# A change to a kernel

A Trainium2 kernel in raw Bass. Each change is traced through the code before it is run; then its result is given, and at the end why.

## The inputs

From the reference program:

~~~python
kernel_name = 'mk_macaron_d1_jaxref_r8_b676f5'
~~~

The reference program's inputs, by name, type and shape:

~~~text
L0_attn_x: float32 [8, 1024, 128]
L0_attn_W_q: float32 [512, 128]
L0_attn_W_k: float32 [512, 128]
L0_attn_W_v: float32 [128, 128]
L0_attn_W_alpha_w: float32 [512, 128]
L0_attn_W_alpha_b: float32 [512]
L0_attn_W_o: float32 [128, 128]
L0_ffn_q_node_w: float32 [15, 128]
L0_ffn_q_node_b: float32 [15]
L0_ffn_q_w1: float32 [16, 128, 64]
L0_ffn_q_b1: float32 [16, 64]
L0_ffn_q_w2: float32 [16, 64, 128]
L0_ffn_q_b2: float32 [16, 128]
L0_ffn_k_node_w: float32 [15, 128]
L0_ffn_k_node_b: float32 [15]
L0_ffn_k_w1: float32 [16, 128, 64]
L0_ffn_k_b1: float32 [16, 64]
L0_ffn_k_w2: float32 [16, 64, 128]
L0_ffn_k_b2: float32 [16, 128]
L0_ffn_v_node_w: float32 [15, 128]
L0_ffn_v_node_b: float32 [15]
L0_ffn_v_w1: float32 [16, 128, 64]
L0_ffn_v_b1: float32 [16, 64]
L0_ffn_v_w2: float32 [16, 64, 128]
L0_ffn_v_b2: float32 [16, 128]
~~~

## The kernel

This version passes the check below. Parts that the changes do not touch are left out, as marked.

~~~python
from contextlib import ExitStack
import concourse.bass as bass
from concourse import mybir
P = 128
D = 128
S = 1024
NB = 8
GB = 4
NG = NB // GB
TB = S // P
NT = GB * TB
NF = 3
NL = 16
FL = NF * NL
HID = 64
NN = NL - 1
SLOTS = -(-(NT + NL - 1) // 4) * 4
QUADS = SLOTS // 4
WCOL = 196
H = 8
DH = 64
HD = H * DH
GH = GB * H
LN_EPS = 1e-5
EPS = 1e-8
ATT_SCALE = 1.0 / float(D) ** 0.5
MIX_SCALE = 1.0 / float(DH) ** 0.5
# ... lines 28 to 34 left out
AX_X = mybir.AxisListType.X
C_ID = 0
C_NEGL = C_ID + P
C_RST = C_NEGL + P
C_THR = C_RST + FL * NT
# ... lines 40 to 42 left out
C_SEL = C_F16 + NF
C_END = C_SEL + GH
class Queue:
    def __init__(self, name, sem):
        self.name, self.sem, self.count, self.items, self.seen = name, sem, 0, [], {}
    def wait(self, *tokens):
        for t in tokens:
            if t is None:
                continue
            if isinstance(t, list):
                self.wait(*t)
                continue
            sem, value = t
            if self.seen.get(sem.name, 0) < value:
                self.seen[sem.name] = value
                self.items.append(lambda e, s=sem, v=value: e.wait_ge(s, v))
    def do(self, fn, *waits):
        self.wait(*waits)
        self.count += 1
        self.items.append(lambda e, f=fn, s=self.sem: f(e).then_inc(s, 1))
        return (self.sem, self.count)
    def quiet(self, fn, *waits):
        self.wait(*waits)
        self.items.append(lambda e, f=fn: f(e))
    def dma(self, fn, flow, *waits):
        self.wait(*waits)
        sem, value = flow.step()
        self.items.append(lambda e, f=fn, s=sem: f(e).then_inc(s, 16))
        return (sem, value)
class Flow:
    def __init__(self, sems):
        self.sems, self.n = sems, 0
    def step(self):
        k = self.n
        self.n += 1
        return self.sems[k % len(self.sems)], 16 * (k // len(self.sems) + 1)
class Slot:
    def __init__(self, ap):
        self.ap, self.free = ap, []
class Ring:
    def __init__(self, slots):
        self.slots, self.n = slots, 0
    def take(self):
        s = self.slots[self.n % len(self.slots)]
        self.n += 1
        return s
def build_kernel(nc, io):
    ctx = ExitStack()
    def sb(name, shape, dt):
        return ctx.enter_context(nc.sbuf_tensor(name, shape, dt))
    def sem(name):
        return ctx.enter_context(nc.semaphore(name))
    def flow(name, n):
        return Flow([sem(f"{name}{i}") for i in range(n)])
    PE = Queue("tensor", sem("s_pe"))
    AC = Queue("scalar", sem("s_act"))
    VE = Queue("vector", sem("s_dve"))
    PO = Queue("gpsimd", sem("s_pool"))
    SP = Queue("sync", sem("s_sp"))
    pairs = [ctx.enter_context(nc.psum_tensor(f"pair{i}", [P, 2, 512], F32)) for i in range(2)]
    singles = [ctx.enter_context(nc.psum_tensor(f"one{i}", [P, 512], F32)) for i in range(4)]
    pair_ring = Ring([Slot(t) for t in pairs])
    bank_ring = Ring([Slot(t) for t in singles])
# ... lines 106 to 112 stand in the diff
    nodew = sb("nodew", [P, NF * NN], F32)
    nodeb = sb("nodeb", [P, NF * NN], F32)
    wq_h = sb("wq_h", [P, 3 * HD], F32R)
    wq_l = sb("wq_l", [P, 3 * HD], F32R)
    wv_h = sb("wv_h", [P, D], F32R)
    wv_l = sb("wv_l", [P, D], F32R)
    wo = sb("wo", [P, D], F32)
    ab_h = sb("ab_h", [1, HD], F32R)
    ab_l = sb("ab_l", [1, HD], F32R)
    one_r = sb("one_r", [1, P], F32R)
    def cc(c, n):
        c = c if c < C_RST else c - FL * NT
        return cst[:, c:c + n]
    ident = cc(C_ID, P)
    X = sb("X", [P, NB * TB, D], F32)
    x_tok = [None] * (NB * TB)
    XH = sb("XH", [P, NT, D], F32)
    xh_free = []
    scr = sb("scr", [P, FL * NT], F32)
    oh = sb("oh", [P, FL * NT], BF16)
    cum = sb("cum", [P, FL * NT], BF16)
    pl = sb("pl", [P, NT * NF, 14], BF16)
# ... lines 135 to 141 stand in the diff
    xq_ring = Ring([Slot(sb(f"xq{i}", [P, 4, D], F32)) for i in range(3)])
    w_ring = Ring([Slot(sb(f"wl{i}", [P, 4, WCOL], F32)) for i in range(3)])
# ... lines 144 to 163 stand in the diff
    wu_free = []
    wu = [sb(f"wu{i}", [2 * GH, S], F32R) for i in range(2)]
    uv_ring = Ring([Slot(sb(f"uv{i}", [P, S], F32)) for i in range(2)])
    yh_ring = Ring([Slot(sb(f"yh{i}", [P, S], F32)) for i in range(1)])
    ysum = Slot(sb("ysum", [P, S], F32))
    seq_slots = [uv_ring.slots[0], uv_ring.slots[1], yh_ring.slots[0], ysum]
# ... lines 170 to 242 stand in the diff
        a = VE.do(lambda e: e.tensor_tensor(w, w, ve, ALU.mult), a)
        a = VE.do(lambda e: e.tensor_scalar(w, w, -0.5, 1.5, ALU.mult, ALU.add), a)
        a = VE.do(lambda e: e.tensor_tensor(r0, r0, w, ALU.mult), a)
        VE.wait(*free)
        for j, i in enumerate(tiles):
            t = VE.do(lambda e, j=j, i=i: e.tensor_scalar(dst[j], X[:, i, :], mv_t[:, j, 0:1], rs_t[:, j:j + 1],
                                                          ALU.subtract, ALU.mult), a)
# ... lines 250 to 277 stand in the diff
            s = VE.do(lambda e, dst=dst, score=score, nbc=nbc: e.tensor_tensor(
                dst, score.ap[:, 0:360].rearrange("p (t n) -> p t n", n=45), nbc, ALU.add), s)
            score.free = [s]
            yield 6.0
        n45 = NT * 45
        a = VE.do(lambda e: e.tensor_scalar(scr[:, 0:n45], scr[:, 0:n45], 0.0, None, ALU.is_ge), s)
        bits = scr[:, 0:n45].rearrange("p (m n) -> p m n", n=NN)
        V = VE.do
        a1 = V(lambda e: e.tensor_copy(pl[:, :, 1], bits[:, :, 0]), a)
# ... lines 287 to 295 left out
            prev = pl[:, :, off:off + 2 * n]
            off += 2 * n
        ohv = oh[:].rearrange("p (f l two i) -> p f l two i", f=NF, two=2, i=NT)
        p4 = prev.rearrange("p (i f) l -> p f l i", f=NF)
        b4 = bits[:, :, 7:15].rearrange("p (i f) l -> p f l i", f=NF)
# ... lines 301 to 310 stand in the diff
        big = scr[:].rearrange("p (c i) -> p c i", i=NT)
        thr = cc(C_THR, NT).unsqueeze(1).to_broadcast([P, FL, NT])
        t = V(lambda e: e.tensor_tensor(big, nn.unsqueeze(2).to_broadcast([P, FL, NT]), thr, ALU.is_gt), t, a)
        t = V(lambda e: e.reduce_sum(m, big, AX_X), t)
        t = V(lambda e: e.tensor_tensor_scan(ci, cc(C_RST16, FL), m, 0.0, ALU.mult, ALU.add), t)
# ... lines 316 to 324 left out
        for f in FORDER:
            bank = bank_ring.take()
            sl_ = slice(f * NL * NT, (f + 1) * NL * NT)
# ... lines 328 to 332 left out
                                                                   ALU.add), r, t)
            bank.free = [r]
            r = V(lambda e, w=w, sl_=sl_: e.tensor_tensor(w, w, oh[:, sl_].rearrange("p (l i) -> p l i", i=NT), ALU.mult), r)
            r = V(lambda e, w=w: e.reduce_sum(posf[:], w.rearrange("p l i -> p i l"), AX_X), r)
            r = V(lambda e, f=f: e.tensor_copy(pos[g][:, f, :], posf[:]), r)
# ... lines 338 to 372 stand in the diff
            x.free = [a]
            xt = xt_ring.take()
            fn = lambda e: e.tensor_copy(xt.ap[:].rearrange("p a b -> p (a b)"), bank.ap[:])
# ... lines 376 to 384 stand in the diff
                                                  start=True, stop=True), tx, tw[j], bank.free)
            xt.free = [a]
            hid = hid_ring.take()
            for j in range(4):
                b1 = w.ap[0:HID, j, HID + D:HID + D + 1]
                if k % 2:
                    b = VE.do(lambda e, j=j, b1=b1: e.tensor_scalar(hid.ap[0:HID, j, :], bank.ap[0:HID, j * P:(j + 1) * P],
                                                                    b1, 0.0, ALU.add, ALU.max), a, hid.free)
                else:
                    b = AC.do(lambda e, j=j, b1=b1: e.activation(hid.ap[0:HID, j, :], bank.ap[0:HID, j * P:(j + 1) * P],
                                                                 ACT.Relu, bias=b1), a, hid.free)
            bank.free = [b]
            st[k] = (hid, b, w, tw)
        def second(k):
            hid, th, w, tw = st.pop(k)
            f, u = todo[k]
            bank = bank_ring.take()
            for j in range(4):
                a = PE.do(lambda e, j=j: e.matmul(bank.ap[:, j * D:(j + 1) * D], hid.ap[:, j, :],
                                                  w.ap[0:HID + 1, j, HID:HID + D], start=True, stop=True), th, bank.free)
            hid.free = [a]
            w.free = [a]
            yo = yo_ring.take()
            fn = lambda e: e.tensor_copy(yo.ap[:].rearrange("p a b -> p (a b)"), bank.ap[:])
            fa = lambda e: e.copy(yo.ap[:].rearrange("p a b -> p (a b)"), bank.ap[:])
            a = AC.do(fa, a, yo.free) if k % 2 else VE.do(fn, a, yo.free)
# ... lines 411 to 553 stand in the diff
                tl = VE.do(lambda e, bank=bank: e.tensor_tensor(mt_l.ap[:], bank.ap[:], mt_h.ap[:].bitcast(F32), ALU.subtract),
# ... lines 555 to 561 stand in the diff
                a = VE.do(lambda e, bank=bank, vd=vd: e.tensor_scalar(vd, bank.ap[:], 0.0, 2.0 * EPS, ALU.is_ge, ALU.mult),
                          a, vt.free)
                a = VE.do(lambda e, bank=bank, vd=vd: e.scalar_tensor_tensor(vd, vd, -EPS, bank.ap[:], ALU.add, ALU.add), a)
                bank.free = [a]
                v_made = a
                yield 4.0
                for j in range(4):
                    r = slice(j * P, (j + 1) * P)
                    i = hb * 4 + j
                    col = slice(b * H, (b + 1) * H)
                    bk = []
                    for n in range(3):
# ... lines 574 to 582 left out
                        if n == 2:
                            PE.do(lambda e, bank=bank: e.matmul(bank.ap[:], one_r[:], ab_h[:], start=False, stop=False))
                            al = PE.do(lambda e, bank=bank: e.matmul(bank.ap[:], one_r[:], ab_l[:], start=False, stop=True))
                        if n == 0:
                            q0 = sp_ring.take()
                            q1 = AC.do(lambda e, bank=bank, q0=q0: e.mul(q0.ap[:], bank.ap[:], MIX_SCALE), a, q0.free)
# ... lines 589 to 600 stand in the diff
                    x = AC.do(lambda e, s=s: e.activation(s.ap[:], s.ap[:], ACT.Ln, bias=1.0), x)
                    x = VE.do(lambda e, s=s, bk=bk: e.scalar_tensor_tensor(s.ap[:], bk[2].ap[:], 0.0, s.ap[:], ALU.max, ALU.add),
                              x)
                    bk[2].free = [x]
# ... lines 605 to 610 left out
        for src, dst, sc in ((tok_a, sa, -1.0), (tok_b, sbb, 1.0)):
# ... lines 612 to 621 left out
        V = VE.do
# ... lines 623 to 636 left out
        VE.wait(*wu_free)
        for w, src in ((wu[0], sa), (wu[1], sbb)):
            h_ = V(lambda e, w=w, src=src: e.tensor_copy(w[0:GH, :], src[:]), a, b_)
            l_ = V(lambda e, w=w, src=src: e.tensor_tensor(w[GH:2 * GH, :], src[:], w[0:GH, :].bitcast(F32), ALU.subtract), h_)
        for s_ in seq_slots:
            s_.free = [l_]
        yield 9.0
# ... lines 644 to 665 stand in the diff
                    yh.free = [n_]
                yield 3.3
            for q in range(2):
                bank = bank_ring.take()
# ... lines 670 to 673 left out
                t0 = g * NT + b * TB + q * 4
                xv = X[:, t0:t0 + 4, :].rearrange("p a b -> p (a b)")
                t = V(lambda e, xv=xv, bank=bank: e.tensor_tensor(xv, xv, bank.ap[:], ALU.add), a)
                bank.free = [t]
                for j in range(4):
# ... lines 679 to 685 stand in the diff
                               ("mixer", mixer(g) if layer == 0 else ())):
                while name in held:
                    yield None
# ... lines 689 to 695 stand in the diff
        r = run[0]
        try:
            cost = next(r[1])
            r[0] = r[0] + cost if cost is not None else run[1][0] + 0.01
        except StopIteration:
            run.remove(r)
    SP.wait(done[-1])
# ... lines 703 to 713 left out
def constants():
# ... lines 715 to 718 left out
    rst = np.ones((FL, NT))
# ... lines 720 to 730 left out
def kernel(**inputs):
# ... lines 732 to 755 left out
    io = {}
    for k, v in arrays.items():
        io[k] = nc.dram_tensor(f"in_{k}", v.shape, mybir.dt.from_np(v.dtype), kind="ExternalInput").ap()
    io["out"] = nc.dram_tensor("out_x", (NB, S, D), F32, kind="ExternalOutput").ap()
# ... lines 760 to 762 left out
~~~

## The check

Each version is built for the chip and then run in the instruction-level simulator with its race detector on. The run must end, and the outputs must be finite and agree with the reference within bounds. A version can fail by a data race, a semaphore race, a deadlock, NaN or inf, wrong values, a read of memory that it has not written, or a refusal by the build. The simulator fills memory that was never written with NaN and refuses most reads of bytes that still belong to an earlier tile.

## Change 1, to the kernel above

~~~diff
--- before.py
+++ after.py
@@ -106,7 +106,6 @@
     xs = {(g, f): nc.dram_tensor(f"xs{g}{f}", [SLOTS * P, D], F32, kind="Internal").ap() for g in range(NG) for f in range(NF)}
     ys = {(g, f): nc.dram_tensor(f"ys{g}{f}", [SLOTS * P, D], F32, kind="Internal").ap() for g in range(NG) for f in range(NF)}
     cst = sb("cst", [P, C_END - FL * NT], F32)
-    rst = sb("rst", [P, FL * NT], BF16)
     negl = sb("negl", [P, P], BF16)
     ones = sb("ones", [P, P], BF16)
     sel = sb("sel", [2 * GH, GH], F32R)
@@ -135,7 +134,7 @@
     stats = sb("stats", [P, TB, 6], F32)
     mv = sb("mv", [P, TB, 2], F32)
     rstd = sb("rstd", [P, 3 * TB], F32)
-    sm = sb("sm", [P, 8, FL], F32)
+    sm = sb("sm", [P, 6, FL], F32)
     posf = sb("posf", [P, NT], F32)
     pos = [sb(f"pos{g}", [P, NF, NT], I32) for g in range(NG)]
     leaf = [sb(f"leaf{g}", [SLOTS, NF], I32) for g in range(NG)]
@@ -144,20 +143,19 @@
     xt_ring = Ring([Slot(sb(f"xt{i}", [P, 4, P], F32)) for i in range(2)])
     hid_ring = Ring([Slot(sb(f"hid{i}", [HID + 1, 4, P], F32)) for i in range(2)])
     yo_ring = Ring([Slot(sb(f"yo{i}", [P, 4, D], F32)) for i in range(2)])
-    raw_ring = Ring([Slot(sb(f"raw{i}", [P, D], F32)) for i in range(6)])
+    raw_ring = Ring([Slot(sb(f"raw{i}", [P, D], F32)) for i in range(5)])
     v_ring = Ring([Slot(sb(f"v{i}", [P, TB, D], F32)) for i in range(2)])
-    qk = {(n, p): Slot(sb(f"{n}{p}", [P, S], F32R)) for n in "qk" for p in "hl"}
-    pr_ring = Ring([Slot(sb(f"pr{i}", [P, S], F32)) for i in range(1)])
+    k_ring = Ring([Slot((sb(f"kh{i}", [P, S], F32R), sb(f"kl{i}", [P, S], F32R))) for i in range(2)])
+    q_ring = Ring([Slot((sb(f"qh{i}", [P, P], F32R), sb(f"ql{i}", [P, P], F32R))) for i in range(2)])
+    pr_ring = Ring([Slot(sb(f"pr{i}", [P, S], F32)) for i in range(2)])
     pt_ring = Ring([Slot(sb(f"pt{i}", [P, 4, P], F32)) for i in range(3)])
     st_ring = Ring([Slot(sb(f"st{i}", [P, 4], F32)) for i in range(4)])
     mt_h = Slot(sb("mt_h", [P, 512], F32R))
     mt_l = Slot(sb("mt_l", [P, 512], F32R))
-    xm = Slot(sb("xm", [P, 4, D], F32))
     m_st = sb("m_st", [P, 4, 6], F32)
     m_mv = sb("m_mv", [P, 4, 2], F32)
     m_rs = sb("m_rs", [P, 12], F32)
-    pr_b = Slot(sb("pr_b", [P, HD], F32))
-    sp_ring = Ring([Slot(sb(f"sp{i}", [P, HD], F32)) for i in range(2)])
+    sp_ring = Ring([Slot(sb(f"sp{i}", [P, HD], F32)) for i in range(3)])
     tok_a = Slot(sb("tok_a", [P, TB, GH], F32))
     tok_b = Slot(sb("tok_b", [P, TB, GH], F32))
     vt = Slot(sb("vt", [P, GB, S], F32))
@@ -170,73 +168,75 @@
     sa, sbb, smx, sl = (s.ap[0:GH] for s in seq_slots)
     f_in = flow("f_in", 1)
     f_const = flow("f_const", 1)
-    f_zero = flow("f_zero", 1)
     f_out = flow("f_out", 1)
     f_xq = flow("f_xq", 3)
     f_w = [flow(f"f_w{j}_", 3) for j in range(4)]
     f_y = flow("f_y", 2)
     f_sc = {(g, f): flow(f"f_sc{g}{f}", 1) for g in range(NG) for f in range(NF)}
-    f_raw = flow("f_raw", 6)
-    f_v = flow("f_v", 2)
+    f_raw = flow("f_raw", 5)
+    f_v = [flow(f"f_v{i}_", 1) for i in range(2)]
     def setup():
-        xq0 = xq_ring.slots[0].ap
-        v0 = v_ring.slots[0].ap.rearrange("p t d -> p (t d)")
-        v1 = v_ring.slots[1].ap.rearrange("p t d -> p (t d)")
-        for c0, n, dst in ((0, C_RST, 0), (C_THR, C_END - C_THR, C_RST)):
-            c = SP.dma(lambda e, c0=c0, n=n, dst=dst: e.dma_start(cst[:, dst:dst + n], io["cst"][:, c0:c0 + n]), f_const)
-        c = SP.dma(lambda e: e.dma_start(nodew[:], io["nodew"]), f_const)
-        c = SP.dma(lambda e: e.dma_start(nodeb[:], io["nodeb"].partition_broadcast(P)), f_const)
+        c = SP.dma(lambda e: e.dma_start(cst[:, 0:C_RST], io["cst"][:, 0:C_RST]), f_const)
+        c = SP.dma(lambda e: e.dma_start(cst[:, C_RST:C_END - FL * NT], io["cst"][:, C_THR:C_END]), f_const)
         xv = io["x"].rearrange("b (t p) d -> p (b t) d", p=P)
         for b in range(NB):
             t = SP.dma(lambda e, b=b: e.dma_start(X[:, b * TB:(b + 1) * TB, :], xv[:, b * TB:(b + 1) * TB, :]), in_flows[b])
             for i in range(TB):
                 x_tok[b * TB + i] = [t]
             if b == 0:
-                c = SP.dma(lambda e: e.dma_start(scr[:], io["cst"][:, C_RST:C_THR]), f_const)
-                c = SP.dma(lambda e: e.dma_start(wo[:], io["wo"]), f_const)
-                c = SP.dma(lambda e: e.dma_start(xq0[:, 0, :], io["wv"]), f_const)
-                c = SP.dma(lambda e: e.dma_start(xq0[0:1, 1:4, :].rearrange("p a b -> p (a b)")[:, 0:384],
-                                                 io["alpha_b"][:, 0:384]), f_const)
-                c = SP.dma(lambda e: e.dma_start(xq_ring.slots[1].ap[0:1, 0, :], io["alpha_b"][:, 384:512]), f_const)
-                c = SP.dma(lambda e: e.dma_start(v0, io["wqka"][:, 0:1024]), f_const)
-                c = SP.dma(lambda e: e.dma_start(v1[:, 0:512], io["wqka"][:, 1024:1536]), f_const)
-        t0 = VE.do(lambda e: e.memset(uv_ring.slots[0].ap[:], 0.0))
+                c = SP.dma(lambda e: e.dma_start(nodew[:], io["nodew"]), f_const)
+                c = SP.dma(lambda e: e.dma_start(nodeb[:], io["nodeb"].partition_broadcast(P)), f_const)
         for r in hid_ring.slots:
-            r.free = [PO.do(lambda e, r=r: e.memset(r.ap[HID:HID + 1], 1.0))]
+            r.free = [VE.do(lambda e, r=r: e.memset(r.ap[HID:HID + 1], 1.0))]
+        zsrc = uv_ring.slots[0].ap
+        t0 = VE.do(lambda e: e.memset(zsrc[:], 0.0))
         VE.do(lambda e: e.memset(ones[:], 1.0))
-        zsrc = uv_ring.slots[0].ap
-        for gf in xs:
-            zv = xs[gf].rearrange("(n p r) d -> n p (r d)", p=P, r=8)
-            for n in range(SLOTS // 8):
-                z = AC.dma(lambda e, n=n, zv=zv: e.dma_start(zv[n], zsrc[:]), f_zero, t0)
-        uv_ring.slots[0].free = [z]
-        V = VE.do
-        V(lambda e: e.tensor_copy(negl[:], cc(C_NEGL, P)), c)
-        V(lambda e: e.tensor_copy(rst[:], scr[:]))
-        V(lambda e: e.tensor_copy(sel[:], cst[0:2 * GH, C_SEL - FL * NT:C_SEL - FL * NT + GH]))
-        V(lambda e: e.memset(one_r[:].bitcast(F32), 1.0))
-        last = None
-        for hi, lo, src in ((wv_h[:], wv_l[:], xq0[:, 0, :]),
-                            (ab_h[:, 0:384], ab_l[:, 0:384], xq0[0:1, 1:4, :].rearrange("p a b -> p (a b)")),
-                            (ab_h[:, 384:512], ab_l[:, 384:512], xq_ring.slots[1].ap[0:1, 0, :]),
+        ones_ready = VE.do(lambda e: e.memset(one_r[:].bitcast(F32), 1.0))
+        zeroed = {}
+        AC.wait(x_tok[TB][0])
+        for g in range(NG):
+            for f in FORDER:
+                zv = xs[g, f].rearrange("(n p r) d -> n p (r d)", p=P, r=8)
+                for n in range(SLOTS // 8):
+                    zeroed[g, f] = AC.dma(lambda e, n=n, zv=zv: e.dma_start(zv[n], zsrc[:]), f_zero[g, f], t0)
+        uv_ring.slots[0].free = list(zeroed.values())
+        return zeroed, c, ones_ready
+    def mixer_weights():
+        v0 = v_ring.slots[0].ap.rearrange("p t d -> p (t d)")
+        v1 = v_ring.slots[1].ap.rearrange("p t d -> p (t d)")
+        SP.dma(lambda e: e.dma_start(wo[:], io["wo"]), f_mw)
+        SP.dma(lambda e: e.dma_start(v1[:, 512:640], io["wv"]), f_mw)
+        SP.dma(lambda e: e.dma_start(v1[0:1, 640:1024], io["alpha_b"][:, 0:384]), f_mw)
+        SP.dma(lambda e: e.dma_start(ysum.ap[0:1, 0:128], io["alpha_b"][:, 384:512]), f_mw)
+        SP.dma(lambda e: e.dma_start(v0, io["wqka"][:, 0:1024]), f_mw)
+        c = SP.dma(lambda e: e.dma_start(v1[:, 0:512], io["wqka"][:, 1024:1536]), f_mw)
+        VE.wait(c)
+        VE.do(lambda e: e.tensor_copy(sel[:], cst[0:2 * GH, C_SEL - FL * NT:C_SEL - FL * NT + GH]))
+        for hi, lo, src in ((wv_h[:], wv_l[:], v1[:, 512:640]),
+                            (ab_h[:, 0:384], ab_l[:, 0:384], v1[0:1, 640:1024]),
+                            (ab_h[:, 384:512], ab_l[:, 384:512], ysum.ap[0:1, 0:128]),
                             (wq_h[:, 0:1024], wq_l[:, 0:1024], v0),
                             (wq_h[:, 1024:1536], wq_l[:, 1024:1536], v1[:, 0:512])):
-            a = V(lambda e, hi=hi, src=src: e.tensor_copy(hi, src))
-            last = V(lambda e, hi=hi, lo=lo, src=src: e.tensor_tensor(lo, src, hi.bitcast(F32), ALU.subtract), a)
-        for s in xq_ring.slots + v_ring.slots:
+            a = VE.do(lambda e, hi=hi, src=src: e.tensor_copy(hi, src))
+            last = VE.do(lambda e, hi=hi, lo=lo, src=src: e.tensor_tensor(lo, src, hi.bitcast(F32), ALU.subtract), a)
+        for s in v_ring.slots + [ysum]:
             s.free = [last]
-        return z, c, last
+        return last
     in_flows = [flow(f"f_in{b}_", 1) for b in range(NB)]
-    zeroed, _, ready = setup()
+    f_mw = flow("f_mw", 1)
+    FORDER = (1, 0, 2)
+    f_zero = {(g, f): flow(f"f_zero{g}{f}_", 1) for g in range(NG) for f in range(NF)}
+    zeroed, cst_tok, ones_ready = setup()
+    negl_ready = VE.do(lambda e: e.tensor_copy(negl[:], cc(C_NEGL, P)), cst_tok)
     out_dram = io["out"].rearrange("b (t p) d -> p (b t) d", p=P)
     def norm(tiles, dst, st_t, mv_t, rs_t, free, src_tok):
         n = len(tiles)
         for j, i in enumerate(tiles):
             a = VE.do(lambda e, j=j, i=i: e.bn_stats(st_t[:, j, :], X[:, i, :]), *src_tok[i])
         for j in range(n):
-            a = VE.do(lambda e, j=j: e.bn_aggr(mv_t[:, j, :], st_t[:, j, :]), a)
+            c = VE.do(lambda e, j=j: e.bn_aggr(mv_t[:, j, :], st_t[:, j, :]), a)
         r0, ve, w = rs_t[:, 0:n], rs_t[:, n:2 * n], rs_t[:, 2 * n:3 * n]
-        a = VE.do(lambda e: e.tensor_scalar(ve, mv_t[:, 0:n, 1], LN_EPS, None, ALU.add), a)
+        a = VE.do(lambda e: e.tensor_scalar(ve, mv_t[:, 0:n, 1], LN_EPS, None, ALU.add), c)
         a = AC.do(lambda e: e.activation(r0, ve, ACT.Ln), a)
         a = AC.do(lambda e: e.activation(r0, r0, ACT.Exp, scale=-0.5), a)
         a = VE.do(lambda e: e.tensor_tensor(w, r0, r0, ALU.mult), a)
@@ -250,28 +250,31 @@
         return t
     sc_done = {}
     def route(g):
-        for hb in range(GB):
+        def normed(hb):
             tiles = [g * NT + hb * TB + j for j in range(TB)]
             dst = [XH[:, hb * TB + j, :] for j in range(TB)]
-            t = norm(tiles, dst, stats, mv, rstd, xh_free, x_tok)
-            if hb == GB - 1:
+            return norm(tiles, dst, stats, mv, rstd, xh_free, x_tok)
+        nt = normed(0)
+        for hb in range(GB):
+            t = nt
+            if hb + 1 < GB:
+                nt = normed(hb + 1)
+            else:
                 del xh_free[:]
             score = bank_ring.take()
             for q in range(2):
                 bank = bank_ring.take()
-                if bank is score:
-                    raise ValueError("bank in use")
                 for j in range(4):
                     i = hb * TB + q * 4 + j
                     a = PE.do(lambda e, j=j, i=i, bank=bank: e.transpose(bank.ap[:, j * P:(j + 1) * P], XH[:, i, :], ident),
-                              t, bank.free, ready)
+                              t, bank.free, cst_tok)
                 xt = xt_ring.take()
                 a = AC.do(lambda e, xt=xt, bank=bank: e.copy(xt.ap[:].rearrange("p a b -> p (a b)"), bank.ap[:]), a, xt.free)
                 bank.free = [a]
                 for j in range(4):
                     k = q * 4 + j
-                    s = PE.do(lambda e, j=j, k=k, xt=xt, score=score: e.matmul(score.ap[:, k * 45:k * 45 + 45], xt.ap[:, j, :], nodew[:],
-                                                                  start=True, stop=True), a, score.free)
+                    s = PE.do(lambda e, j=j, k=k, xt=xt, score=score: e.matmul(
+                        score.ap[:, k * 45:k * 45 + 45], xt.ap[:, j, :], nodew[:], start=True, stop=True), a, score.free)
                 xt.free = [s]
             nbc = nodeb[:].unsqueeze(1).to_broadcast([P, TB, NF * NN])
             dst = scr[:, hb * TB * 45:(hb + 1) * TB * 45].rearrange("p (t n) -> p t n", n=45)
@@ -301,10 +304,14 @@
         for f in range(NF):
             a1 = V(lambda e, f=f: e.tensor_tensor(ohv[:, f, :, 1, :], p4[:, f], b4[:, f], ALU.mult), a)
             a2 = V(lambda e, f=f: e.tensor_tensor(ohv[:, f, :, 0, :], p4[:, f], ohv[:, f, :, 1, :], ALU.subtract), a1)
-        a = V(lambda e: e.tensor_tensor_scan(cum[:], rst[:], oh[:], 0.0, ALU.mult, ALU.add), a2)
+        rst = scr[:, 0:FL * NT // 2].bitcast(BF16)
+        a = V(lambda e: e.memset(rst, 1.0), a2)
+        a = V(lambda e: e.memset(rst.rearrange("p (c i) -> p c i", i=NT)[:, :, 0:1], 0.0), a)
+        a = V(lambda e: e.tensor_tensor_scan(cum[:], rst, oh[:], 0.0, ALU.mult, ALU.add), a)
         tot = bank_ring.take()
         c3 = cum[:].rearrange("p (c i) -> p c i", i=NT)
-        t = PE.do(lambda e: e.matmul(tot.ap[:, 0:FL], ones[:], c3[:, :, NT - 1], start=True, stop=True), a, tot.free)
+        t = PE.do(lambda e: e.matmul(tot.ap[:, 0:FL], ones[:], c3[:, :, NT - 1], start=True, stop=True), a, tot.free,
+                  negl_ready, ones_ready)
         m, ci, base, nn = sm[:, 0, :], sm[:, 1, :], sm[:, 2, :], sm[:, 3, :]
         t = V(lambda e: e.tensor_copy(nn, tot.ap[:, 0:FL]), t)
         tot.free = [t]
@@ -338,35 +345,38 @@
             for i in range(NT):
                 tk = PO.dma(lambda e, f=f, i=i: e.indirect_dma_start(
                     xs[g, f], bass.IndirectOffsetOnAxis(ap=pos[g][:, f, i:i + 1], axis=0), XH[:, i, :], None),
-                    f_sc[g, f], r, zeroed)
+                    f_sc[g, f], r, zeroed[g, f])
             sc_done[g, f] = tk
             xh_free.append(tk)
             yield 3.0
         leaf_tok[g] = u
     leaf_tok = {}
-    FORDER = (1, 0, 2)
     y_done = {}
     y_last = [None]
     def leaves(g):
         todo = [(f, u) for f in FORDER for u in range(QUADS)]
         n = len(todo)
         st = {}
-        def load(k):
+        def load_x(k):
             f, u = todo[k]
             c0 = u * 4 * P
             x = xq_ring.take()
+            tx = SP.dma(lambda e: e.dma_start(x.ap[:], xs[g, f][c0:c0 + 4 * P].rearrange("(t p) d -> p t d", p=P)),
+                        f_xq, x.free, sc_done[g, f])
+            xin[k] = (x, tx)
+        def load_w(k):
+            f, u = todo[k]
             w = w_ring.take()
-            tx = SP.dma(lambda e, x=x: e.dma_start(x.ap[:], xs[g, f][c0:c0 + 4 * P].rearrange("(t p) d -> p t d", p=P)),
-                        f_xq, x.free, sc_done[g, f])
             tw = []
             for j in range(4):
-                def go(e, j=j, w=w):
+                def go(e, j=j):
                     r = e.value_load(leaf[g][u * 4 + j:u * 4 + j + 1, f:f + 1], min_val=0, max_val=FL - 1)
                     return e.dma_start(w.ap[:, j, :], io["wp"][bass.ds(r, 1)].rearrange("o p c -> p (o c)"))
                 tw.append(SP.dma(go, f_w[j], w.free, leaf_tok[g]))
-            st[k] = (x, tx, w, tw)
+            win[k] = (w, tw)
+        xin, win = {}, {}
         def turn(k):
-            x, tx, w, tw = st[k]
+            x, tx = xin.pop(k)
             bank = bank_ring.take()
             for j in range(4):
                 a = PE.do(lambda e, j=j: e.transpose(bank.ap[:, j * P:(j + 1) * P], x.ap[:, j, :], ident), tx, bank.free)
@@ -376,9 +386,10 @@
             fa = lambda e: e.copy(xt.ap[:].rearrange("p a b -> p (a b)"), bank.ap[:])
             a = AC.do(fa, a, xt.free) if k % 2 else VE.do(fn, a, xt.free)
             bank.free = [a]
-            st[k] = (xt, a, w, tw)
+            st[k] = (xt, a)
         def first(k):
-            xt, tx, w, tw = st[k]
+            xt, tx = st[k]
+            w, tw = win.pop(k)
             bank = bank_ring.take()
             for j in range(4):
                 a = PE.do(lambda e, j=j: e.matmul(bank.ap[0:HID, j * P:(j + 1) * P], w.ap[:, j, 0:HID], xt.ap[:, j, :],
@@ -411,143 +422,181 @@
             bank.free = [a]
             c0 = u * 4 * P
             t = SP.dma(lambda e: e.dma_start(ys[g, f][c0:c0 + 4 * P].rearrange("(t p) d -> p t d", p=P), yo.ap[:]),
-                       f_y, a, y_read.get((g, f)))
+                       f_y, a)
             yo.free = [t]
             y_done[g, f] = [y_last[0], t]
             y_last[0] = t
-        load(0)
-        for k in range(n + 2):
-            if 0 <= k - 2:
-                second(k - 2)
-            if k + 1 < n and k + 1 >= 1:
-                load(k + 1)
-            if 0 <= k - 1 < n:
-                first(k - 1)
+        for k in range(3):
+            load_x(k)
+        for k in range(3):
+            load_w(k)
+        turn(0)
+        for k in range(n + 1):
             if k < n:
-                turn(k)
+                first(k)
+            if k + 1 < n:
+                turn(k + 1)
+            if k:
+                second(k - 1)
+                if k + 2 < n:
+                    load_w(k + 2)
+            if k + 3 < n:
+                load_x(k + 3)
             yield 2.3
-    y_read = {}
     def attention(g, last_layer):
-        for b in range(GB):
-            gathered = {}
-            for name, f in (("k", 1), ("q", 0)):
-                hi, lo = qk[name, "h"], qk[name, "l"]
-                for q in range(2):
-                    bank = bank_ring.take()
-                    for j in range(4):
-                        raw = raw_ring.take()
-                        i = b * TB + q * 4 + j
-                        t = PO.dma(lambda e, raw=raw, i=i, f=f: e.indirect_dma_start(
-                            raw.ap[:], None, ys[g, f], bass.IndirectOffsetOnAxis(ap=pos[g][:, f, i:i + 1], axis=0)),
-                            f_raw, raw.free, y_done[g, f])
-                        a = PE.do(lambda e, raw=raw, j=j, bank=bank: e.transpose(bank.ap[:, j * P:(j + 1) * P], raw.ap[:], ident),
-                                  t, bank.free)
-                        raw.free = [a]
-                    y_read[g, f] = t
-                    c = slice(q * 512, (q + 1) * 512)
-                    a = AC.do(lambda e, bank=bank, c=c, hi=hi: e.copy(hi.ap[:, c], bank.ap[:]), a, hi.free)
-                    a2 = VE.do(lambda e, bank=bank, c=c, hi=hi, lo=lo: e.tensor_tensor(
-                        lo.ap[:, c], bank.ap[:], hi.ap[:, c].bitcast(F32), ALU.subtract), a, lo.free)
-                    bank.free = [a2]
-                    gathered[name] = a2
-                    if q == 0 and b < 0:
-                        yield 1.0
-            v = v_ring.take()
-            for i in range(TB):
-                tv = PO.dma(lambda e, v=v, i=i, b=b: e.indirect_dma_start(
+        kk, vv, qq, state = {}, {}, {}, {}
+        n_q = GB * TB
+        def fetch(f, i):
+            raw = raw_ring.take()
+            t = PO.dma(lambda e: e.indirect_dma_start(
+                raw.ap[:], None, ys[g, f], bass.IndirectOffsetOnAxis(ap=pos[g][:, f, i:i + 1], axis=0)),
+                f_raw, raw.free, y_done[g, f])
+            return raw, t
+        def split(hi, lo, bank, cols, a, free):
+            a = AC.do(lambda e: e.copy(hi, bank.ap[:, 0:cols]), a, free)
+            a = VE.do(lambda e: e.tensor_tensor(lo, bank.ap[:, 0:cols], hi.bitcast(F32), ALU.subtract), a)
+            bank.free = [a]
+            return a
+        def keys(b, half, raws):
+            if half == 0:
+                kk[b] = [k_ring.take(), []]
+            slot = kk[b][0]
+            bank = bank_ring.take()
+            for j, (raw, t) in enumerate(raws):
+                a = PE.do(lambda e, j=j, raw=raw: e.transpose(bank.ap[:, j * P:(j + 1) * P], raw.ap[:], ident), t, bank.free)
+                raw.free = [a]
+            c = slice(half * 512, (half + 1) * 512)
+            kk[b][1].append(split(slot.ap[0][:, c], slot.ap[1][:, c], bank, 512, a, slot.free))
+        def query(n, raw, t):
+            slot = q_ring.take()
+            bank = bank_ring.take()
+            a = PE.do(lambda e: e.transpose(bank.ap[:, 0:P], raw.ap[:], ident), t, bank.free)
+            raw.free = [a]
+            qq[n] = (slot, split(slot.ap[0][:], slot.ap[1][:], bank, P, a, slot.free))
+        def fetch_v(b, i0, i1):
+            if i0 == 0:
+                vv[b] = [v_ring.take(), []]
+            v = vv[b][0]
+            for i in range(i0, i1):
+                t = PO.dma(lambda e, i=i: e.indirect_dma_start(
                     v.ap[:, i, :], None, ys[g, 2], bass.IndirectOffsetOnAxis(ap=pos[g][:, 2, b * TB + i:b * TB + i + 1], axis=0)),
-                    f_v, v.free, y_done[g, 2])
-            y_read[g, 2] = tv
-            ready_qk = [gathered["k"], gathered["q"]]
-            state = {}
-            def scores(i, half):
-                if half == 0:
-                    state[i] = pair_ring.take()
-                s = state[i]
-                r = slice(i * P, (i + 1) * P)
-                c = slice(half * 512, (half + 1) * 512)
-                PE.do(lambda e: e.matmul(s.ap[:, half, :], qk["q", "h"].ap[:, r], qk["k", "h"].ap[:, c], start=True, stop=False),
-                      *ready_qk, s.free)
-                PE.do(lambda e: e.matmul(s.ap[:, half, :], qk["q", "h"].ap[:, r], qk["k", "l"].ap[:, c], start=False, stop=False))
-                a = PE.do(lambda e: e.matmul(s.ap[:, half, :], qk["q", "l"].ap[:, r], qk["k", "h"].ap[:, c], start=False,
-                                             stop=True))
-                for sl_ in qk.values():
-                    sl_.free = [a]
-                if half == 1:
-                    st = st_ring.take()
-                    m = VE.do(lambda e: e.reduce_max(st.ap[:, 0:1], s.ap[:].rearrange("p a b -> p (a b)"), AX_X), a, st.free)
-                    m = VE.do(lambda e: e.tensor_scalar(st.ap[:, 1:2], st.ap[:, 0:1], -ATT_SCALE, None, ALU.mult), m)
-                    state[i] = (s, st, m)
-            def expo(i):
-                s, st, m = state[i]
-                pr = pr_ring.take()
-                x = AC.do(lambda e: e.activation(pr.ap[:], s.ap[:].rearrange("p a b -> p (a b)"), ACT.Exp, bias=st.ap[:, 1:2],
-                                                 scale=ATT_SCALE, accum_out=st.ap[:, 2:3]), m, pr.free)
-                s.free = [x]
-                state[i] = (pr, st, x)
-            def turn(i, half):
-                pr, st, x = state[i]
-                bank = bank_ring.take()
-                for j in range(4):
-                    c = half * 4 + j
-                    a = PE.do(lambda e, j=j, c=c: e.transpose(bank.ap[:, j * P:(j + 1) * P], pr.ap[:, c * P:(c + 1) * P], ident),
-                              x, bank.free)
-                pr.free = [a]
-                pt = pt_ring.take()
-                a = VE.do(lambda e: e.tensor_copy(pt.ap[:].rearrange("p a b -> p (a b)"), bank.ap[:]), a, pt.free) if half else \
-                    AC.do(lambda e: e.copy(pt.ap[:].rearrange("p a b -> p (a b)"), bank.ap[:]), a, pt.free)
-                bank.free = [a]
-                return pt, a
-            def values(i, half, pt, a, o):
-                for j in range(4):
-                    c = half * 4 + j
-                    r = PE.do(lambda e, j=j, c=c, v=v: e.matmul(o.ap[:, 0:D], pt.ap[:, j, :], v.ap[:, c, :], start=(c == 0),
-                                                           stop=(c == TB - 1)), a, o.free, v_tok)
-                pt.free = [r]
-                return r
-            def close(i, o, r):
-                pr, st, x = state.pop(i)
-                t = VE.do(lambda e: e.tensor_scalar(st.ap[:, 3:4], st.ap[:, 2:3], 2.0, None, ALU.mult), x)
-                t = VE.do(lambda e: e.reciprocal(st.ap[:, 3:4], st.ap[:, 3:4]), t)
-                xi = g * NT + b * TB + i
-                t = VE.do(lambda e: e.scalar_tensor_tensor(X[:, xi, :], o.ap[:, 0:D], st.ap[:, 3:4], X[:, xi, :],
-                                                           ALU.mult, ALU.add), t, r)
-                o.free = [t]
-                st.free = [t]
-                x_tok[xi] = [t]
-                return t
-            v_tok = [tv, (f_v.sems[(f_v.n - 2) % 2], 16 * ((f_v.n - 2) // 2 + 1))]
-            yield 4.0
-            scores(0, 0)
-            scores(0, 1)
-            expo(0)
-            yield 1.5
-            for i in range(TB):
-                pt0, a0 = turn(i, 0)
-                if i + 1 < TB:
-                    scores(i + 1, 0)
-                pt1, a1 = turn(i, 1)
-                o = bank_ring.take()
-                r = values(i, 0, pt0, a0, o)
-                if i + 1 < TB:
-                    scores(i + 1, 1)
-                    expo(i + 1)
-                r = values(i, 1, pt1, a1, o)
-                t = close(i, o, r)
-                v.free = [r]
-                yield 4.0
-            if last_layer:
+                    f_v[b % 2], v.free, y_done[g, 2])
+            vv[b][1] = [t]
+        def scores(n, half):
+            slot, tq = qq[n]
+            ks, tk = kk[n // TB]
+            if half == 0:
+                state[n] = pair_ring.take()
+            s = state[n]
+            c = slice(half * 512, (half + 1) * 512)
+            (qh, ql), (kh, kl) = slot.ap, ks.ap
+            PE.do(lambda e: e.matmul(s.ap[:, half, :], qh[:], kh[:, c], start=True, stop=False), tq, tk, s.free)
+            PE.do(lambda e: e.matmul(s.ap[:, half, :], qh[:], kl[:, c], start=False, stop=False))
+            a = PE.do(lambda e: e.matmul(s.ap[:, half, :], ql[:], kh[:, c], start=False, stop=True))
+            slot.free = [a]
+            ks.free = [a]
+            if half == 1:
+                st = st_ring.take()
+                m = VE.do(lambda e: e.reduce_max(st.ap[:, 0:1], s.ap[:].rearrange("p a b -> p (a b)"), AX_X), a, st.free)
+                m = VE.do(lambda e: e.tensor_scalar(st.ap[:, 1:2], st.ap[:, 0:1], -ATT_SCALE, None, ALU.mult), m)
+                state[n] = (s, st, m)
+        def expo(n):
+            s, st, m = state[n]
+            pr = pr_ring.take()
+            x = AC.do(lambda e: e.activation(pr.ap[:], s.ap[:].rearrange("p a b -> p (a b)"), ACT.Exp, bias=st.ap[:, 1:2],
+                                             scale=ATT_SCALE, accum_out=st.ap[:, 2:3]), m, pr.free)
+            s.free = [x]
+            state[n] = (pr, st, x)
+        def turn(n, half):
+            pr, st, x = state[n]
+            bank = bank_ring.take()
+            for j in range(4):
+                c = half * 4 + j
+                a = PE.do(lambda e, j=j, c=c: e.transpose(bank.ap[:, j * P:(j + 1) * P], pr.ap[:, c * P:(c + 1) * P], ident),
+                          x, bank.free)
+            pr.free = [a]
+            pt = pt_ring.take()
+            if half:
+                a = VE.do(lambda e: e.tensor_copy(pt.ap[:].rearrange("p a b -> p (a b)"), bank.ap[:]), a, pt.free)
+            else:
+                a = AC.do(lambda e: e.copy(pt.ap[:].rearrange("p a b -> p (a b)"), bank.ap[:]), a, pt.free)
+            bank.free = [a]
+            return pt, a
+        def values(n, half, pt, a, o):
+            v, tv = vv[n // TB]
+            for j in range(4):
+                c = half * 4 + j
+                r = PE.do(lambda e, j=j, c=c: e.matmul(o.ap[:, 0:D], pt.ap[:, j, :], v.ap[:, c, :], start=(c == 0),
+                                                       stop=(c == TB - 1)), a, o.free, tv)
+            pt.free = [r]
+            v.free = [r]
+            return r
+        def close(n, o, r):
+            pr, st, x = state.pop(n)
+            t = VE.do(lambda e: e.tensor_scalar(st.ap[:, 3:4], st.ap[:, 2:3], 2.0, None, ALU.mult), x)
+            t = VE.do(lambda e: e.reciprocal(st.ap[:, 3:4], st.ap[:, 3:4]), t)
+            xi = g * NT + n
+            t = VE.do(lambda e: e.scalar_tensor_tensor(X[:, xi, :], o.ap[:, 0:D], st.ap[:, 3:4], X[:, xi, :],
+                                                       ALU.mult, ALU.add), t, r)
+            o.free = [t]
+            st.free = [t]
+            x_tok[xi] = [t]
+            return t
+        keys(0, 0, [fetch(1, i) for i in range(4)])
+        keys(0, 1, [fetch(1, 4 + i) for i in range(4)])
+        first_q = [fetch(0, i) for i in range(2)]
+        yield 2.0
+        for n in range(2):
+            query(n, *first_q[n])
+            scores(n, 0)
+            scores(n, 1)
+            if n == 0:
+                fetch_v(0, 0, TB)
+                nq = fetch(0, 2)
+        query(2, *nq)
+        expo(0)
+        yield 4.0
+        for n in range(n_q):
+            b, i = divmod(n, TB)
+            more = b + 1 < GB
+            if i in (2, 4) and more:
+                raws = [fetch(1, (b + 1) * TB + (i - 2) * 2 + j) for j in range(4)]
+            if n + 3 < n_q:
+                nq = fetch(0, n + 3)
+            if i in (5, 6) and more:
+                fetch_v(b + 1, (i - 5) * 4, (i - 4) * 4)
+            pt0, a0 = turn(n, 0)
+            if n + 1 < n_q:
+                expo(n + 1)
+            if n + 2 < n_q:
+                scores(n + 2, 0)
+            pt1, a1 = turn(n, 1)
+            o = bank_ring.take()
+            r = values(n, 0, pt0, a0, o)
+            if n + 2 < n_q:
+                scores(n + 2, 1)
+            r = values(n, 1, pt1, a1, o)
+            t = close(n, o, r)
+            yield 4.1
+            if n + 3 < n_q:
+                query(n + 3, *nq)
+            if i in (2, 4) and more:
+                keys(b + 1, (i - 2) // 2, raws)
+                yield 0.5
+            if last_layer and i == TB - 1:
                 c = slice((g * GB + b) * TB, (g * GB + b + 1) * TB)
                 done.append(SP.dma(lambda e, c=c: e.dma_start(out_dram[:, c, :], X[:, c, :]), f_out, t))
     done = []
     def mixer(g):
+        ready = mixer_ready[0]
         for b in range(GB):
             for hb in range(2):
                 t0 = g * NT + b * TB + hb * 4
-                t = norm([t0 + j for j in range(4)], [xm.ap[:, j, :] for j in range(4)], m_st, m_mv, m_rs, xm.free, x_tok)
+                xm = sp_ring.take()
+                t = norm([t0 + j for j in range(4)], [xm.ap[:, j * D:(j + 1) * D] for j in range(4)], m_st, m_mv, m_rs, xm.free, x_tok)
                 bank = bank_ring.take()
                 for j in range(4):
-                    a = PE.do(lambda e, j=j, bank=bank: e.transpose(bank.ap[:, j * P:(j + 1) * P], xm.ap[:, j, :], ident),
+                    a = PE.do(lambda e, j=j, bank=bank, xm=xm: e.transpose(bank.ap[:, j * P:(j + 1) * P], xm.ap[:, j * D:(j + 1) * D], ident),
                               t, bank.free)
                 xm.free = [a]
                 a = AC.do(lambda e, bank=bank: e.copy(mt_h.ap[:], bank.ap[:]), a, mt_h.free)
@@ -555,7 +604,7 @@
                            a, mt_l.free)
                 bank.free = [tl]
                 bank = bank_ring.take()
-                PE.do(lambda e, bank=bank: e.matmul(bank.ap[:], wv_h[:], mt_h.ap[:], start=True, stop=False), tl, bank.free)
+                PE.do(lambda e, bank=bank: e.matmul(bank.ap[:], wv_h[:], mt_h.ap[:], start=True, stop=False), tl, bank.free, ready)
                 PE.do(lambda e, bank=bank: e.matmul(bank.ap[:], wv_h[:], mt_l.ap[:], start=False, stop=False))
                 a = PE.do(lambda e, bank=bank: e.matmul(bank.ap[:], wv_l[:], mt_h.ap[:], start=False, stop=True))
                 vd = vt.ap[:, b, hb * 512:(hb + 1) * 512]
@@ -589,12 +638,11 @@
                             bank.free = [q1]
                         if n == 1:
                             p = VE.do(lambda e, bk=bk, q0=q0: e.tensor_tensor(
-                                pr_b.ap[:], q0.ap[:], bk[1].ap[:], ALU.mult), a, q1, pr_b.free)
+                                q0.ap[:], q0.ap[:], bk[1].ap[:], ALU.mult), a, q1)
                             bk[1].free = [p]
+                            p = VE.do(lambda e, i=i, col=col, q0=q0: e.reduce_sum(
+                                tok_b.ap[:, i, col], q0.ap[:].rearrange("p (h d) -> p h d", h=H), AX_X), p, tok_b.free)
                             q0.free = [p]
-                            p = VE.do(lambda e, i=i, col=col: e.reduce_sum(
-                                tok_b.ap[:, i, col], pr_b.ap[:].rearrange("p (h d) -> p h d", h=H), AX_X), p, tok_b.free)
-                            pr_b.free = [p]
                     s = sp_ring.take()
                     x = AC.do(lambda e, s=s, bk=bk: e.activation(s.ap[:], bk[2].ap[:], ACT.Abs), al, s.free)
                     x = AC.do(lambda e, s=s: e.activation(s.ap[:], s.ap[:], ACT.Exp, scale=-1.0), x)
@@ -644,22 +692,24 @@
         for b in range(GB):
             for h in range(H):
                 c = sel[:, b * H + h:b * H + h + 1].to_broadcast([2 * GH, P])
-                pu = pair_ring.take()
-                pw = pair_ring.take()
-                for pp, w in ((pu, wu[1]), (pw, wu[0])):
-                    for q in range(2):
-                        a = PE.do(lambda e, pp=pp, q=q, c=c, w=w: e.matmul(pp.ap[:, q, :], c, w[:, q * 512:(q + 1) * 512],
-                                                                           start=True, stop=True), l_, pp.free)
-                    if pp is pu:
-                        au = a
                 uv = uv_ring.take()
-                m = V(lambda e, uv=uv, pu=pu, b=b: e.tensor_tensor(uv.ap[:], pu.ap[:].rearrange("p a b -> p (a b)"),
-                                                                  vt.ap[:, b, :], ALU.mult), au, v_made, uv.free)
-                pu.free = [m]
                 yh = ysum if h == 0 else yh_ring.take()
-                n_ = V(lambda e, uv=uv, yh=yh, pw=pw: e.tensor_tensor_scan(
-                    yh.ap[:], pw.ap[:].rearrange("p a b -> p (a b)"), uv.ap[:], 0.0, ALU.mult, ALU.add), a, m, yh.free)
-                pw.free = [n_]
+                VE.wait(uv.free, yh.free)
+                n_ = None
+                for q in range(2):
+                    cs = slice(q * 512, (q + 1) * 512)
+                    pu, pw = bank_ring.take(), bank_ring.take()
+                    au = PE.do(lambda e, pu=pu, cs=cs, c=c: e.matmul(pu.ap[:], c, wu[1][:, cs], start=True, stop=True),
+                               l_, pu.free)
+                    aw = PE.do(lambda e, pw=pw, cs=cs, c=c: e.matmul(pw.ap[:], c, wu[0][:, cs], start=True, stop=True),
+                               pw.free)
+                    m = V(lambda e, uv=uv, pu=pu, b=b, cs=cs: e.tensor_tensor(uv.ap[:, cs], pu.ap[:], vt.ap[:, b, cs],
+                                                                             ALU.mult), au, v_made)
+                    pu.free = [m]
+                    init = yh.ap[:, 511:512] if q else 0.0
+                    n_ = V(lambda e, uv=uv, yh=yh, pw=pw, cs=cs, init=init: e.tensor_tensor_scan(
+                        yh.ap[:, cs], pw.ap[:], uv.ap[:, cs], init, ALU.mult, ALU.add), aw, m, n_)
+                    pw.free = [n_]
                 uv.free = [n_]
                 if h:
                     n_ = V(lambda e, yh=yh: e.tensor_tensor(ysum.ap[:], ysum.ap[:], yh.ap[:], ALU.add), n_)
@@ -679,7 +729,7 @@
                     x_tok[t0 + j] = [t]
             ysum.free = [a]
         vt.free = [n_]
-        wu_free[:] = [a]
+        wu_free[:] = [aw]
     def stream(g):
         for layer in range(2):
             for name, part in (("route", route(g)), ("leaves", leaves(g)), ("attention", attention(g, layer == 1)),
@@ -689,7 +739,10 @@
                 held.add(name)
                 yield from part
                 held.discard(name)
+                if name == "route" and g == 0 and layer == 0:
+                    mixer_ready.append(mixer_weights())
     held = set()
+    mixer_ready = []
     run = [[0.0, stream(0)], [OFFSET, stream(1)]]
     while run:
         run.sort(key=lambda r: r[0])
~~~

### Trace

1. The diff, in order.
 - SBUF: `rst` goes; `sm` drops from 8 to 6 rows; `raw_ring` from 6 to 5. `qk` becomes `k_ring` (2 pairs of [P,S]) and `q_ring` (2 pairs of [P,P]). `pr_ring` goes from 1 to 2, `sp_ring` from 2 to 3; `xm` and `pr_b` go.
 - Semaphores: `f_zero` per (g,f), `f_raw` 5, `f_v` two one-semaphore flows, new `f_mw`.
 - `setup` is split; `mixer_weights` stages through `v_ring` and `ysum` after the first route. The `hid` memset moves from PO to VE.
 - `norm`: the `bn_aggr` chain is loosened. `route`: one norm runs ahead; `rst` is built inside `scr`.
 - `leaves`: loads are split and issued earlier; the `y_read` wait goes.
 - `attention`: pipelined over 32 query tiles.
 - `mixer`: `xm` from `sp_ring`, product in place in `q0`, scan in two halves on `bank_ring`.
 - `stream`: calls `mixer_weights`.

2. SBUF growth per partition: -3072 (rst), -384 (sm), -512 (raw), +2048 (q; k equals the old qk), +4096 (pr), -2048 (xm), -2048 (pr_b), +2048 (sp) = +128 bytes. That is small. Printed uses of `sm` are rows 0 to 3; the lines that might use more are left out.

3. Setup constants. `f_const` now carries four DMAs, and `cst_tok` is the last, value 64. The Trainium skill warns that an intermediate count of a shared semaphore proves nothing; 64 is the full total, so it proves all four. PE waits `cst_tok` before its first transpose, covering `ident` and `nodew`. VE waits it at `negl_ready`, covering `nodeb` and the thresholds. `ones` and `one_r` reach PE through `ones_ready` at the `tot` matmul.

4. Zeroing. SLOTS = 48, so each (g,f) gets 6 DMAs, and `zeroed[g,f]` is 96, the total. Scatters wait on their own tensor's token. `uv_ring.slots[0].free` holds all six tokens, and `Queue.wait` accepts them. `AC.wait(x_tok[TB][0])` names a load that SP issues with no wait, so it is met.

5. `hid` row 64 on VE: `first` waits `hid.free` on VE or AC, and PE waits that result before reading 65 rows. Closed.

6. Does `mixer_weights` overwrite anything live? `held` keeps "route" with stream 0 until it ends, and the call follows in the same resume. No leaves, attention or mixer has run by then, so `v_ring` and `ysum` are untouched. Six DMAs give 96, and `VE.wait(c)` takes all of them. `v0` is 1024 wide; in `v1`, 0:512, 512:640 and 640:1024 are disjoint. Slots get `free = [last]`, and the first `wv_h` matmul waits `ready`, which also covers `wo`, `sel` and `ab_*` for later PE work. `mixer_ready[0]` is read when the generator first runs, after the append.

7. `norm`. Every `bn_aggr` waits the last `bn_stats`, whose count covers all; `ve` waits the last aggregate `c`. With a norm ahead, can `mv` or `rstd` be overwritten early? The next `bn_aggr` waits a VE count above the previous norm's last reads; the AC write of `r0` waits a still later VE count. Closed. `xh_free` is cleared at hb=3, after `normed(3)` was issued at hb=2, so all four norms waited the scatters.

8. `rst` in `scr`. 768 fp32 columns as bf16 are 1536 = 48*32, the scan length. `bits` occupies columns 0 to 1439 and is last read by the loop ending in `a2`; the first memset waits `a2`, a VE count above all those reads. Ones with zeros at i=0 restart the sum per class. The edit to `constants` that shows the old pattern is left out, but the scan's use of `NT - 1` as a per-class total agrees. The later write of `big` waits `t, a`, with `a` the scan. The size-changing bitcast is legal if the builder scales the last dimension, which the Trainium skill does not say.

9. `leaves`, n=36. Prologue: x and w slots 0, 1, 2, then `turn(0)`. k=0: first(0), turn(1), load_x(3) into slot 0, freed by turn(0). k=1: first(1), turn(2), second(0), load_w(3) into slot 0, just freed. k=35: first(35), second(34); k=36: second(35). `hid` k%2 was freed by second(k-2). `xt` likewise alternates. Flows step with rings, so one DMA is in flight per semaphore.

10. Is the removed `y_read` wait needed? It ordered layer 0 gathers from `ys` before layer 1 stores. Each raw gather is awaited by a PE transpose and each v gather through `tv` by `values`. Layer 1 stores wait AC/VE copies of PE results later on that queue, so every gather has landed. Closed.

11. Attention, raw ring. Keys use slots 0-3, then 4,0,1,2; queries 3, 4, then slot 0 after query(0) and keys freed it. At n=2 four key fetches plus one query fetch fill all five slots; query(5) and keys free them before n=3 fetches. `f_raw` has five semaphores in step.

12. q and pair rings. query(2) reuses slot 0 after scores(0). At n, query(n+3) takes the slot of n+1, whose scores were issued at n-1. scores(n+2) takes the pair that expo(n) released. Four `st` slots cover n, n+1, n+2. expo(n+1) takes the other `pr`, freed by turn(n-1,1). The last trips, n=29 to 31, are guarded by `< n_q`.

13. Keys. keys(b+1) at i=2 and 4 write the slot of b-1, whose `free` is its last scores. VE's low half waits AC, which waited `slot.free`. Both halves exist before scores(n+2) crosses at i=6, and `tk` holds both tokens.

14. `f_v`. Batch b puts eight DMAs on `f_v[b % 2]`; `values` waits the last, +128. Could batch b+2 satisfy this early? Its DMAs wait `v.free`, the last `values` of b, which comes after that wait. GB=4 keeps slot and semaphore parity across attentions.

15. PSUM. `o` is held with no other take until `close`; `keys` and `query` take and free inside one call. AC reads before VE in `split`, and `bank.free` is the VE token. `score` plus two banks fit in four, with no yield between.

16. Mixer. `xm` is [P,512] and is freed by its transposes. The product overwrites `q0` after `q1`, and `q0.free` follows the reduction. The release of `s` lies in left-out lines. In the scan, trip q=1 starts from `yh.ap[:, 511:512]` and waits `n_`, the scan that wrote it. The Trainium skill says VectorE needs a semaphore for such a same-engine read of a fresh scalar; `aw, m, n_` provides it. Only one tensor input is PSUM. `aw` is the last reader of `wu`, so `wu_free` is right.

17. Lambdas that run later bind loop variables or use locals of a fresh call. Every wait names a token already created in build order, so no cycle forms. Output DMAs wait the tile-7 `close`; the final wait takes the `f_out` total.

18. Weighing: no fault is found in the printed lines. The riskiest new access is the in-place `rst` in `scr`, closed by `memset(rst, 1.0), a2` and by the `t, a` wait on `big`; next is the dropped `y_read`, closed by PE's waits on every gather. What remains is the bitcast and the left-out lines. The forecast is a pass.

Verdict before the run: it passes the check (chance of passing: 83 in 100).

### Result

The version passed the check.

## Why change 1 passed

A near version failed with a data race:

~~~text
RaceCondition: Serialization hazard (Pool instruction with Q7 core 0 writing SBUF partitions 64-79 then Pool instruction with Q7 core 4 writing SBUF partitions 64-79): the earlier instruction is Pool instruction #6 and engine Pool is only synchronized with Pool instructions through #4 when the current instruction issues; two Q7 cores both reading, or both writing, the same 16 SBUF partitions at the same time can corrupt data and hang the Pool engine (seen on trn2 hardware). Make the Pool engine wait for the earlier instruction's completion before it issues the current one.
Earlier instruction:
[cut]
~~~

From that version to this one (the hunks that bear on the fault; 3 others are left out):

~~~diff
--- before.py
+++ after.py
@@ -188,9 +188,9 @@
                 c = SP.dma(lambda e: e.dma_start(nodeb[:], io["nodeb"].partition_broadcast(P)), f_const)
         for r in hid_ring.slots:
-            r.free = [PO.do(lambda e, r=r: e.memset(r.ap[HID:HID + 1], 1.0))]
+            r.free = [VE.do(lambda e, r=r: e.memset(r.ap[HID:HID + 1], 1.0))]
         zsrc = uv_ring.slots[0].ap
-        t0 = PO.do(lambda e: e.memset(zsrc[:], 0.0))
-        PO.do(lambda e: e.memset(ones[:], 1.0))
-        ones_ready = PO.do(lambda e: e.memset(one_r[:].bitcast(F32), 1.0))
+        t0 = VE.do(lambda e: e.memset(zsrc[:], 0.0))
+        VE.do(lambda e: e.memset(ones[:], 1.0))
+        ones_ready = VE.do(lambda e: e.memset(one_r[:].bitcast(F32), 1.0))
         zeroed = {}
         AC.wait(x_tok[TB][0])
~~~

The deciding rule is the message's: two Q7 cores must not both write the same 16 SBUF partitions at once, so Pool must wait for the earlier instruction. The Trainium skill also says consecutive Pool instructions are no barrier.

The near version put every setup memset on `PO`. `r.ap[HID:HID + 1]` starts at partition 64, so core 0 serves partition 64. `zsrc[:]` starts at 0 on 128 partitions, so core 4 serves 64-79. The message matches "core 0 … 64-79 then … core 4"; the pair is likely the second `hid` memset and `zsrc`, though the rest of the message is cut. Neither carried a wait. This version uses `VE.do(lambda e, r=r: e.memset(r.ap[HID:HID + 1], 1.0))` and `VE.do` for `zsrc`, which leaves no Pool memset in the printed setup. In the kernel before the change, the `hid` memsets were on `PO`, but both start at 64 and the `zsrc` memset was already on `VE`.

Two other differing places, in the hunks left out above, look like hazards (not run). Fetching `first_q` before `keys(0, 1)` gives its first fetch slot 4 of five, which the last key fetch then retakes unread. A mixer on `pair_ring` could take a pair that the other stream's attention holds across a yield.

On a chip. No chip run of this version is shown, and a pass in the simulator leaves that open.

The trace in hindsight. The forecast was right. Step 11 decided the raw ring: keys in 4,0,1,2, queries in 3,4, so no unread slot is retaken. Step 5 closed the `hid` move by data order only; the Pool core overlap was never weighed. Step 12 counted pairs within one stream and left sharing with the mixer unasked; `bank_ring` in the scan keeps it safe. False is step 8, "The edit to `constants`": the diff holds no edit there. Steps 2, 8 and 16 rested partly on left-out lines, and step 8 also on how the bitcast scales. The pass settles the bitcast for the build and simulator. The sums recount: +128 bytes, 64, 96, +128, 1536.

To carry over. When setup memsets move to Pool, compare the start partitions of neighbouring instructions: cores count from each start, so a one-row write at 64 and a full write from 0 need a wait between them.
